# A change to a kernel

A Trainium2 kernel in raw Bass. Each change is traced through the code before it is run; then its result is given, and at the end why.

## The inputs

From the reference program:

~~~python
kernel_name = 'mk_decoder_preln_d1_seqx_r8_9f9217'
~~~

The reference program's inputs, by name, type and shape:

~~~text
x: float32 [128, 64, 128]
ctx_1024: float32 [128, 64, 128]
mask_Bx1xSxS2_bf0: bool [128, 1, 64, 64]
L0_attn_qkv_w: float32 [384, 128]
L0_attn_qkv_b: float32 [384]
L0_attn_out_w: float32 [128, 128]
L0_attn_out_b: float32 [128]
L0_xattn_wq_w: float32 [128, 128]
L0_xattn_wq_b: float32 [128]
L0_xattn_wk_w: float32 [128, 128]
L0_xattn_wk_b: float32 [128]
L0_xattn_wv_w: float32 [128, 128]
L0_xattn_wv_b: float32 [128]
L0_xattn_wo_w: float32 [128, 128]
L0_xattn_wo_b: float32 [128]
L0_xattn_ln_g: float32 [128]
L0_xattn_ln_b: float32 [128]
L0_ffn_centroids: float32 [8, 128]
L0_ffn_ln_g: float32 [8, 128]
L0_ffn_ln_b: float32 [8, 128]
L0_ffn_w1: float32 [8, 512, 128]
L0_ffn_b1: float32 [8, 512]
L0_ffn_w2: float32 [8, 128, 512]
L0_ffn_b2: float32 [8, 128]
~~~

## The kernel

This version passes the check below. Parts that the changes do not touch are left out, as marked.

~~~python
from contextlib import ExitStack
import numpy as np
import concourse.bass as bass
from concourse import mybir
FP32 = mybir.dt.float32
F32R = mybir.dt.float32r
BF16 = mybir.dt.bfloat16
I32 = mybir.dt.int32
U32 = mybir.dt.uint32
ALU = mybir.AluOpType
ACT = mybir.ActivationFunctionType
AX = mybir.AxisListType
P = 128
D = 128
H, HD = 16, 8
# ... lines 16 to 18 left out
E, F = 8, 512
FC = F // P
EPS = 1e-5
NEG = -1.0e30
RB = 8
# ... lines 24 to 32 left out
    def done(self, name):
        assert self.names[self.next] == name, (self.names[self.next], name)
        self.next = (self.next + 1) % len(self.names)
        return self.sem, 1
class Stage:
    def __init__(self, name, pieces, total, sem):
        self.piece = {}
        for p in pieces.split("|"):
            steps = Steps(sem(f"{name}_{p.split()[0]}"), p, total)
            self.piece.update({step: steps for step in p.split()})
    def done(self, name):
        return self.piece[name].done(name)
class Group:
    def __init__(self, c, it=None):
        self.c, self.it = c, it
        self.n = c if it is None else it * 2 + c
        self.half = c // 2 if it is None else it + c // 2
        self.par = c % 2
    def back(self, k):
        return Group(self.c - k, self.it)
    def within(self, total):
        return self.it is not None or 0 <= self.c < total
class Block:
    def __init__(self, c, it=None, step=0):
        self.c, self.it, self.step = c, it, step
        self.n = c if it is None else it * step + c
        self.half = c // 2 if it is None else it * (step // 2) + c // 2
        self.quarter = c // 4 if it is None else it * (step // 4) + c // 4
        self.turn = c // RB if it is None or step < RB else it * (step // RB) + c // RB
    def within(self, total):
        return self.it is not None or 0 <= self.c < total
    def on(self, k):
        return Block(self.c + k, self.it, self.step)
# ... lines 66 to 74 left out
def wait(eng, steps, n, name, alone=False):
    if isinstance(steps, Stage):
        steps = steps.piece[name]
    wait_for(eng, steps.sem, steps.at(n, name), alone)
def wait_dma(eng, sems, g, count=1):
    wait_for(eng, sems[g.par], (g.half + 1) * (16 * count))
def decoder_kernel(nc, x, ctx, mask, wself, wcross, bcol, brow, cent, w1t, lngb, b1c, w2t, b2r,
# ... lines 82 to 84 left out
    NT = T // P
    NG = NT // J
    CAP = T + P
    NBLK = NT + E
# ... lines 89 to 94 left out
    with es:
        def sb(name, shape, dt=FP32):
            return es.enter_context(nc.sbuf_tensor(name, shape, dt))
        def two(name, shape, dt=FP32):
            return [sb(f"{name}_{i}", shape, dt) for i in range(2)]
# ... lines 100 to 108 left out
        cf = sb("cf", [P, 4 * SQ + D + P + 4 + 4 + E + NT + P + NBLK])
# ... lines 110 to 114 left out
        identf = cf[:, o:o + P]
# ... lines 116 to 124 left out
        blkno = cf[:, o:o + NBLK]
# ... lines 126 to 137 left out
        w1 = sb("w1", [P, E, F])
# ... lines 139 to 144 left out
        xin = two("xin", [P, J, D])
        xn = two("xn", [P, J, D])
        xT = sb("xT", [P, TG])
        t1 = two("t1_", [P, TG])
        t2 = two("t2_", [P, TG])
# ... lines 150 to 155 left out
        qst = two("qst", [P, 4, TG], F32R)
        qex = sb("qex", [P, 4, 4, TG], F32R)
        kst = two("kst", [P, 4, 2 * J, P], F32R)
        qz = two("qz", [P, 2 * J, P], F32R)
        kex = two("kex", [P, 4, TG], F32R)
        vau = two("vau", [P, J, H, 32])
        mx = sb("mx", [P, J, H])
        mt = sb("mt", [P, J, 4, 2, 4], BF16)
        prob = two("prob", [P, 512])
        ot = sb("ot", [P, J, 4, 2, 2, 16])
        rd = sb("rd", [P, J, 4, 2, 2])
        on = sb("on", [P, J, 2, 2, 4, HD])
        ont = two("ont", [P, J, 2, 2, 32])
        xr = two("xr", [P, J, D])
        cin = two("cin", [P, J, D])
        cxT = sb("cxT", [P, TG])
        x1 = two("x1", [P, J, D])
# ... lines 173 to 178 left out
        r2s = two("r2s", [P, J, 2, D])
        y1 = sb("y1", [P, J, D])
        yn = sb("yn", [P, J, D])
        pay = two("pay", [P, J, ROW])
        xp = sb("xp", [P, J, D])
        xpT = sb("xpT", [P, TG])
        stat = {s: sb(f"stat_{s}", [P, J, 6]) for s in "LTURQ"}
        mv = {s: sb(f"mv_{s}", [P, J, 2]) for s in "LTURQ"}
        ve = {s: sb(f"ve_{s}", [P, J]) for s in "LTURQ"}
        rs = {s: sb(f"rs_{s}", [P, J]) for s in "LTURQ"}
        nb = {s: sb(f"nb_{s}", [P, J]) for s in "LTU"}
        rc = sb("rc", [P, J])
        rm = sb("rm", [P, J])
        mx8 = sb("mx8", [P, J, 8])
        ix8 = sb("ix8", [P, J, 8], U32)
        idf = sb("idf", [P, J])
        ohb = sb("ohb", [P, J, E], BF16)
        ea = sb("ea", [P, J])
        ea1 = sb("ea1", [P, J])
        cnt = sb("cnt", [P, E])
        rk = sb("rk", [P, J, E])
        slf = sb("slf", [P, J])
        sli = two("sli", [P, J], I32)
        ti = sb("ti", [P, E], I32)
        nbf = sb("nbf", [P, E])
        cum = sb("cum", [P, E])
        geb = sb("geb", [P, NBLK, E])
        gnb = sb("gnb", [P, NBLK, E])
        bex = sb("bex", [P, NBLK])
        bst = sb("bst", [P, NBLK])
        btf = sb("btf", [P, 2, NBLK])
        bti = sb("bti", [P, 2, NBLK], I32)
        pri = sb("pri", [P, E], I32)
        padt = sb("padt", [P, ROW])
        rb = [sb(f"rb{i}", [P, ROW]) for i in range(RB)]
        idi = [sb(f"idi{i}", [P, 1], I32) for i in range(4)]
# ... lines 215 to 227 stand in the diff
        pe_s = stage_steps("pe_scores_for_max", "s0 | s1 | s2 | s3 | m0 m1")
        pe_a = stage_steps("pe_attention", "s0 | s1 | s2 | s3 | p0 | p1 | p2 | p3")
        pe_t = stage_steps("pe_cross", "cT | out | KV | xT | gram | Q2 | R | o2")
        pe_r = stage_steps("pe_route", "xT | aff | rank")
        ac_l = stage_steps("act_norm_x", "n")
        ac_f = stage_steps("act_front", "xT | V0 V1 | qhi | z0 z1 | khi | x0 x1 x2 x3")
        ac_s = stage_steps("act_maxima", "m0 m1 | e1 e2 e3")
        ac_a = stage_steps("act_exp", "e0 | e1 | e2 | e3")
        ac_t = stage_steps("act_cross", "cT | k0 k1 v | n | xT | Q2 | R | z")
        ac_r = stage_steps("act_route", "xT | id ea")
        dv_l = stage_steps("dve_norm_x", "b0 b1 a0 a1")
        dv_f = stage_steps("dve_front", "q1 q2 | k1 k2")
        dv_s = stage_steps("dve_maxima", "m0 | m1 | m2 | m3 | hi lo | e0")
        dv_a = stage_steps("dve_attention", "ot | rd n0 n1 n2 n3 tr")
        dv_t = stage_steps("dve_cross", "x1 b0 b1 a0 a1 | mt | y0 y1 c0 c1 d0 d1")
        dv_r = stage_steps("dve_route", "b0 b1 a0 a1 | c p0 p1 | d0 d1 e0 e1 | cm B | "
                           "g0 g1 i0 i1 idm o0 o1 | al1 al | rk tot pr sl si")
        po_l = stage_steps("pool_norm_x", "eps pow mr nb")
        po_f = stage_steps("pool_front", "qf | qlo | kf | klo")
        po_t = stage_steps("pool_cross", "xb | eps pow mr nb | xnb x1b | eps2 pow2 mr2 nb2 | zg | x2")
        po_r = stage_steps("pool_route", "eps pow | eps2 pow2 | A R C")
        d_x = [sem(f"dma_x{i}") for i in range(2)]
        d_xr = [sem(f"dma_x_again{i}") for i in range(2)]
        d_c = [sem(f"dma_ctx{i}") for i in range(2)]
        d_q = [sem(f"dma_q_stack{i}") for i in range(2)]
        d_k = [sem(f"dma_k_stack{i}") for i in range(2)]
        d_s = [sem(f"dma_scatter{i}") for i in range(2)]
        d_const = sem("dma_constants")
        d_late = sem("dma_late_constants")
        d_mask = sem("dma_mask")
        d_weights = sem("dma_ffn_weights")
        d_pad = sem("dma_pad_rows")
        s_vec = sem("setup_vector")
        s_pool = sem("setup_pool")
        s_pe = sem("setup_tensor")
        s_tab = sem("block_table")
        s_part = sem("setup_bias_parts")
        s_pads = sem("pad_rows_known")
        s_gain = sem("gain_in_weights")
        s_b1 = sem("offset_in_bias")
        s_zero = sem("setup_vector_zeros")
        s_pz = sem("setup_pool_zeros")
        s_mask = sem("setup_mask")
        s_chain = sem("block_table_chain")
# ... lines 272 to 278 stand in the diff
            wait(eng, ffn[kind], n, kind)
        def wait_rows(eng, b):
            wait_for(eng, d_rb[b.c % RB], (b.turn + 1) * 16)
        def wait_out(eng, b):
            wait_for(eng, d_o[b.c % 4], b.quarter * 16)
        block = es.enter_context(nc.Block())
        DEPTH = 5
        FIRST, TOTAL = DEPTH + 2, NG + DEPTH
        QUIET = 2
        LOOPS = (NG - 1 - FIRST) // 2
        def stage(g, back, op, *args):
            if g.back(back).within(NG):
                op(g.back(back), *args)
        def rounds(eng, one, before_last=None, early=None):
            for i in range(FIRST):
                one(Group(i))
                if early:
                    early(i)
            with eng.Fori(0, LOOPS) as it:
                one(Group(FIRST, it))
                one(Group(FIRST + 1, it))
            for i in range(FIRST + 2 * LOOPS, TOTAL + 1):
                if i >= NG + QUIET - 1 and before_last:
                    before_last(i - (NG + QUIET - 1))
                one(Group(i))
        BANK = {
            "x_turned": bank[0],
            "queries": bank[0],
            "values": bank[0],
            "max_scores0": bank[0],
            "max_scores3": bank[0],
            "max_rows0": bank[0],
            "through_output": bank[0],
            "keys": bank[1],
            "max_scores2": bank[1],
            "max_rows1": bank[1],
            "scores3": bank[1],
            "max_scores1": bank[2],
            "ctx_turned": bank[2],
            "values_keys": bank[2],
            "x1_turned": bank[2],
            "x2_turned": bank[2],
            "affinities": bank[2],
            "cross_keys_values": bank[3],
            "scores2": bank[3],
            "cross_queries": bank[3],
            "scores0": bank[4],
            "weighted": bank[4],
            "projected": bank[4],
            "scores1": bank[5],
            "cross_output": bank[6],
            "ranks": bank[6],
# ... lines 331 to 333 left out
        def _(sp):
# ... lines 335 to 339 left out
            def late_loads(i):
# ... lines 341 to 348 left out
                if i < 4:
                    part = slice(i * E // 4, (i + 1) * E // 4)
                    sp.dma_start(w1[:, part, :], w1t[:, part, :]).then_inc(d_weights, 16)
                    sp.dma_start(w2[:, part, :, :], w2t[:, part, :, :]).then_inc(d_weights, 16)
            def load_x(g):
                wait(sp, ac_l, g.n - 2, "n")
                sp.dma_start(xin[g.par][:, :, :],
                             x_rows[bass.ds(g.n * TG, TG), :].rearrange("(j p) d -> p j d", j=J)
                             ).then_inc(d_x[g.par], 16)
            def load_again(g):
                wait(sp, dv_t, g.n - 2, "x1")
                sp.dma_start(xr[g.par][:, :, :],
                             x_rows[bass.ds(g.n * TG, TG), :].rearrange("(j p) d -> p j d", j=J)
                             ).then_inc(d_xr[g.par], 16)
                wait(sp, pe_t, g.n - 2, "cT")
                sp.dma_start(cin[g.par][:, :, :],
                             c_rows[bass.ds(g.n * TG, TG), :].rearrange("(j p) d -> p j d", j=J)
                             ).then_inc(d_c[g.par], 16)
            def stack_q(g):
                if g.it is None and g.n == 0:
                    sp.wait_ge(s_vec, 1)
                    sp.wait_ge(s_pool, 1)
                wait(sp, dv_s, g.n - 2, "e0")
# ... lines 372 to 378 left out
            def stack_k(g):
                if g.it is None and g.n == 0:
# ... lines 381 to 398 left out
            for e in range(E // 2):
                at = nc.sync.value_load(pri[0:1, e:e + 1], min_val=0, max_val=(e + 1) * CAP - P)
                sp.dma_start(rows[bass.ds(at, P), :], padt[:, :]).then_inc(d_pad, 16)
# ... lines 402 to 405 left out
            def fetch(b):
                wait_b(sp, "pool_id", b.n - RB)
                wait_b(sp, "dve_yo", b.n - RB)
                at = nc.sync.value_load(bti[0:1, 1, bass.ds(b.n, 1)], min_val=0, max_val=E * CAP)
                sp.dma_start(rb[b.c % RB][:, :], rows[bass.ds(at, P), :]).then_inc(d_rb[b.c % RB], 16)
            for c in range(RB):
                fetch(Block(c))
            with nc.sync.Fori(1, NBLK // RB) as it:
                for u in range(RB):
                    fetch(Block(u, it, RB))
            for i in range(4):
                sp.wait_ge(d_o[i], 16 * NBLK // RB)
        @block.tensor
        def _(pe):
            mm, tr = nc.tensor.matmul, nc.tensor.transpose
            pe.wait_ge(d_const, 16 * N_CONST)
            pe.wait_ge(s_vec, 2)
            mm(M[0][:, 0:D], bvx[:, :], WO, start=True, stop=True).then_inc(s_pe, 1)
            BEFORE = {
# ... lines 425 to 454 left out
                "cross_keys_values": [(ac_t, "Q2", -2), (ac_a, "e2", -1), (ac_t, "v", -1)],
                "scores2": [(ac_t, "v", 0), (ac_t, "Q2", -2), (ac_a, "e2", -1)],
                "cross_queries": [(ac_a, "e2", 1), (ac_t, "v", 1), (ac_t, "Q2", -1)],
                "scores0": [(dv_t, "x1", -1), (dv_a, "ot", -1), (ac_a, "e0", -1)],
                "weighted": [(ac_a, "e0", 0), (dv_t, "x1", -1), (dv_a, "ot", -1)],
                "projected": [(dv_a, "ot", 0), (ac_a, "e0", 0), (dv_t, "x1", -1)],
                "scores1": [(ac_a, "e1", -1)],
# ... lines 462 to 464 left out
            def free(g, use):
                for stage, name, ahead in BEFORE[use] if g.it is None else BEFORE[use][:1]:
                    wait(pe, stage, g.n + ahead, name)
            def x_turned(g):
                wait(pe, ac_l, g.n, "n")
                free(g, "x_turned")
                for j in range(J):
                    last = tr(BANK["x_turned"][:, j * P:(j + 1) * P], xn[g.par][:, j, :], identf)
                last.then_inc(*pe_f.done("xT"))
            def queries(g):
                wait(pe, ac_f, g.n, "xT")
                free(g, "queries")
                for i, w in enumerate((WQ, WQR)):
                    last = mm(BANK["queries"][:, i * TG:(i + 1) * TG], w, xT[:, :], start=True, stop=True)
                last.then_inc(*pe_f.done("QQ"))
            def keys(g):
                wait(pe, ac_f, g.n, "xT")
                free(g, "keys")
                for i, w in enumerate((WK, WKR)):
                    last = mm(BANK["keys"][:, i * TG:(i + 1) * TG], w, xT[:, :], start=True, stop=True)
                last.then_inc(*pe_f.done("KK"))
            def values(g):
                wait(pe, ac_f, g.n, "xT")
                free(g, "values")
                for j in range(J):
                    last = mm(BANK["values"][:, j * D:(j + 1) * D], xT[:, j * P:(j + 1) * P], WV,
                              start=True, stop=True)
                last.then_inc(*pe_f.done("V"))
            def max_scores(g, k):
# ... lines 494 to 497 left out
                mm(bank_[:, :], ident_b[:, :], negq_b[:, :], start=True, stop=False)
                for j in range(J):
                    for b in range(2):
                        q = 2 * j + b
                        last = mm(bank_[:, 256 * j:256 * j + 256], qz[g.par][strip, q, :],
# ... lines 503 to 505 left out
            def max_rows(g):
                wait(pe, dv_s, g.n, "lo")
                for i in range(2):
                    free(g, f"max_rows{i}")
                    for h_ in range(2):
                        for j in range(J):
                            last = mm(BANK[f"max_rows{i}"][96:104, (2 * h_ + j) * P:(2 * h_ + j + 1) * P],
# ... lines 513 to 515 left out
            def scores(g, k):
                j, c = k // 2, k % 2
                if k == 0:
                    wait_dma(pe, d_k, g, 12)
                    wait(pe, dv_s, g.n, "e0")
# ... lines 521 to 523 left out
                mm(bank_[:, :], ident_b[:, :], negk_b[:, :], start=True, stop=False)
                for r_ in range(2):
                    for b in range(2):
                        q = 2 * j + b
                        last = mm(bank_[:, 256 * r_:256 * r_ + 256], kst[g.par][:, 2 * c + r_, q, :],
# ... lines 529 to 531 left out
            def weighted(g, k):
# ... lines 533 to 537 left out
                for i in range(8):
# ... lines 539 to 541 left out
                    last = mm(o_, vau[g.par][:, j, h, :], prob[k % 2][:, i * SQ:(i + 1) * SQ],
                              start=True, stop=True, tile_position=(0, 32 * (h // 4)))
                last.then_inc(*pe_a.done(f"p{k}"))
            def ctx_turned(g):
                wait_dma(pe, d_c, g)
                free(g, "ctx_turned")
                for j in range(J):
                    last = tr(BANK["ctx_turned"][:, j * P:(j + 1) * P], cin[g.par][:, j, :], identf)
                last.then_inc(*pe_t.done("cT"))
            def projected(g):
                wait(pe, dv_a, g.n, "tr")
                free(g, "projected")
                for j in range(J):
                    last = mm(BANK["projected"][:, j * D:(j + 1) * D],
# ... lines 556 to 558 left out
            def x1_turned(g):
                wait(pe, ac_t, g.n, "n")
                free(g, "x1_turned")
                for j in range(J):
                    last = tr(BANK["x1_turned"][:, j * P:(j + 1) * P], xn1[:, j, :], identf)
                last.then_inc(*pe_t.done("xT"))
            def cross_keys_values(g):
                wait(pe, ac_t, g.n, "cT")
                free(g, "cross_keys_values")
                for j in range(J):
                    o_ = BANK["cross_keys_values"][:, j * 256:(j + 1) * 256]
                    mm(o_, ones_b[:, :], bkv[:, :], start=True, stop=False)
                    last = mm(o_, cxT[:, j * P:(j + 1) * P], wc[:, 1:3, :], start=False, stop=True)
                last.then_inc(*pe_t.done("KV"))
            def cross_queries(g):
                wait(pe, ac_t, g.n, "xT")
                free(g, "cross_queries")
                mm(BANK["cross_queries"][:, 0:TG], wc[:, 0, :], xT1[:, :], start=True, stop=True
                   ).then_inc(*pe_t.done("Q2"))
            def values_keys(g):
                wait(pe, ac_t, g.n, "v")
                free(g, "values_keys")
                for j in range(J):
                    last = mm(BANK["values_keys"][:, j * 256:(j + 1) * 256], v2[:, j, :], k2[:, j, :, :],
                              start=True, stop=True)
                last.then_inc(*pe_t.done("gram"))
            def through_output(g):
                wait(pe, dv_t, g.n, "mt")
                free(g, "through_output")
                for j in range(J):
                    for b in range(2):
                        last = mm(BANK["through_output"][:, (2 * j + b) * D:(2 * j + b + 1) * D],
                                  mt2[:, j, b, :], wc[:, 3, :], start=True, stop=True)
                last.then_inc(*pe_t.done("R"))
            def cross_output(g):
# ... lines 594 to 596 left out
                for j in range(J):
                    last = mm(BANK["cross_output"][:, j * 256:(j + 1) * 256], q2[:, j * P:(j + 1) * P],
                              r2s[g.par][:, j, :, :], start=True, stop=True)
                last.then_inc(*pe_t.done("o2"))
            def x2_turned(g):
                wait(pe, dv_r, g.n, "p1")
                free(g, "x2_turned")
                for j in range(J):
                    last = tr(BANK["x2_turned"][:, j * P:(j + 1) * P], xp[:, j, :], identf)
                last.then_inc(*pe_r.done("xT"))
            def affinities(g):
                wait(pe, ac_r, g.n, "xT")
                free(g, "affinities")
                for j in range(J):
                    last = mm(BANK["affinities"][:, j * E:(j + 1) * E], xpT[:, j * P:(j + 1) * P], cT[:, :],
                              start=True, stop=True)
                last.then_inc(*pe_r.done("aff"))
            def ranks(g):
# ... lines 615 to 617 left out
                for j in range(J + 1):
                    for i in range(min(j + 1, J)):
                        last = mm(bank_[:, j * E:(j + 1) * E], tri_b[:, :] if i == j else ones_b[:, :],
                                  ohb[:, i, :], start=i == 0, stop=i == min(j, J - 1))
                last.then_inc(*pe_r.done("rank"))
            def expert_offsets(part):
# ... lines 624 to 630 left out
                for e in range(part * count, min(E, (part + 1) * count)):
                    for c in range(FC):
                        last = mm(BANK["scores1"][:, e * FC + c:e * FC + c + 1],
                                  w1[:, e, c * P:(c + 1) * P], gb[:, 1, e:e + 1], start=True, stop=True)
# ... lines 635 to 638 left out
                stage(g, 2, through_output)
                stage(g, 2, weighted, 3)
                stage(g, 3, cross_queries)
                stage(g, 1, max_rows)
                stage(g, 1, ctx_turned)
                stage(g, 3, cross_output)
                stage(g, 0, x_turned)
                stage(g, 4, x2_turned)
                stage(g, 0, queries)
                stage(g, 0, keys)
                stage(g, 2, projected)
                stage(g, 0, values)
                stage(g, 1, cross_keys_values)
                stage(g, 4, affinities)
                stage(g, 1, scores, 0)
                stage(g, 1, scores, 1)
                stage(g, 0, max_scores, 0)
                stage(g, 4, ranks)
                stage(g, 0, max_scores, 1)
                stage(g, 0, max_scores, 2)
                stage(g, 1, scores, 2)
                stage(g, 0, max_scores, 3)
                stage(g, 1, weighted, 0)
                stage(g, 1, values_keys)
                stage(g, 1, weighted, 1)
                stage(g, 1, scores, 3)
                stage(g, 2, x1_turned)
            rounds(nc.tensor, one, expert_offsets)
            wait(pe, dv_r, NG - 1, "tot")
            def expert(b):
                return nc.tensor.value_load(bti[0:1, 0, bass.ds(b.n, 1)], min_val=0, max_val=E - 1)
            def transposed(b):
# ... lines 671 to 691 stand in the diff
                wait_b(pe, "dve_relu", b.n)
                wait_b(pe, "dve_yb", b.n - 1)
                for c in range(FC):
                    last = mm(M[1][:, 0:D], hT[u][:, c, :], w2[:, bass.ds(e, 1), c, :],
                              start=c == 0, stop=c == FC - 1)
                last.then_inc(*ffn["pe_y"].done("pe_y"))
# ... lines 698 to 716 stand in the diff
            transposed(Block(1))
# ... lines 718 to 724 stand in the diff
            def norm_x(g):
                wait(ac, po_l, g.n, "nb")
                wait(ac, pe_f, g.n - 2, "xT")
                for j in range(J):
                    last = act(xn[g.par][:, j, :], xin[g.par][:, j, :], ACT.Identity,
                               bias=nb["L"][:, j:j + 1], scale=rs["L"][:, j:j + 1])
                last.then_inc(*ac_l.done("n"))
            def x_turned(g):
                wait(ac, pe_f, g.n, "xT")
                wait(ac, pe_f, g.n - 1, "QQ")
                wait(ac, pe_f, g.n - 1, "KK")
                wait(ac, pe_f, g.n - 1, "V")
                cp(xT[:, :], BANK["x_turned"][:, 0:TG]).then_inc(*ac_f.done("xT"))
            def values(g):
                wait(ac, pe_f, g.n, "V")
                wait(ac, pe_a, g.n - 2, "p3")
                for b in range(2):
                    cp(vau[g.par][64 * b:64 * b + 64, :, :, 16 * b:16 * b + HD],
                       BANK["values"][64 * b:64 * b + 64, 0:TG].rearrange("p (j h d) -> p j h d", j=J, h=H)
                       ).then_inc(*ac_f.done(f"V{b}"))
            def q_high(g):
                wait(ac, po_f, g.n, "qf")
                wait_dma(ac, d_q, g.back(1), 12)
                cp(qhi[:, :], qf[:, :]).then_inc(*ac_f.done("qhi"))
            def q_padded(g):
                wait(ac, po_f, g.n, "qf")
                wait(ac, pe_s, g.n - 2, "s3")
                qd = qz[g.par][:, :, :].rearrange("p (j b) (c q) -> p j b c q", b=2, c=2)
                qs_ = qf[:, :].rearrange("p (j b q) -> p j b q", j=J, b=2)
                for b in range(2):
                    cp(qd[:, :, b, b, :], qs_[:, :, b, :]).then_inc(*ac_f.done(f"z{b}"))
            def k_high(g):
                wait(ac, po_f, g.n, "kf")
                wait_dma(ac, d_k, g.back(1), 12)
                diag = khi[:, :, :].rearrange("p (j b) (c k) -> p j b c k", b=2, c=2)
                for b in range(2):
                    last = cp(diag[:, :, b, b, :],
# ... lines 762 to 769 left out
            def max_rows(g):
                wait_dma(ac, d_q, g, 12)
                wait(ac, ac_s, g.n - 2, "e3")
                wait(ac, dv_s, g.n - 2, "e0")
                for i in range(2):
                    wait(ac, pe_s, g.n, f"m{i}")
                    cp(qst[g.par][96:104, 2 * i:2 * i + 2, :].rearrange("p r t -> p (r t)"),
# ... lines 777 to 790 left out
            def ctx_turned(g):
                wait(ac, pe_t, g.n, "cT")
                wait(ac, pe_t, g.n - 1, "KV")
                cp(cxT[:, :], BANK["ctx_turned"][:, 0:TG]).then_inc(*ac_t.done("cT"))
            def cross_keys_values(g):
# ... lines 796 to 798 left out
                for b in range(2):
                    rows_ = slice(64 * b, 64 * b + 64)
                    cp(k2[rows_, :, b, :], kv[rows_, :, 0, :]).then_inc(*ac_t.done(f"k{b}"))
                cp(v2[:, :, :], kv[:, :, 1, :]).then_inc(*ac_t.done("v"))
# ... lines 803 to 810 left out
            def x1_turned(g):
                wait(ac, pe_t, g.n, "xT")
                wait(ac, pe_t, g.n - 1, "Q2")
                cp(xT1[:, :], BANK["x1_turned"][:, 0:TG]).then_inc(*ac_t.done("xT"))
# ... lines 815 to 819 left out
            def through_output(g):
                wait(ac, pe_t, g.n, "R")
                wait(ac, pe_t, g.n - 2, "o2")
                cp(r2s[g.par][:, :, :, :].rearrange("p j b d -> p (j b d)"), BANK["through_output"][:, :]
# ... lines 824 to 831 left out
            def x2_turned(g):
                wait(ac, pe_r, g.n, "xT")
                wait(ac, pe_r, g.n - 1, "aff")
                cp(xpT[:, :], BANK["x2_turned"][:, 0:TG]).then_inc(*ac_r.done("xT"))
            def exp_affinity(g):
                wait(ac, po_t, g.n, "x2")
                cp(pay[g.par][:, :, C_ID], tokid[:, bass.ds(g.n * J, J)]).then_inc(*ac_r.done("id"))
# ... lines 839 to 850 left out
                stage(g, 1, q_by_head)
                stage(g, 4, x2_turned)
                stage(g, 0, q_high)
                stage(g, 0, q_padded)
                stage(g, 0, values)
                stage(g, 0, k_by_head)
                stage(g, 0, k_high)
                stage(g, 1, cross_keys_values)
                stage(g, 1, exp, 0)
                stage(g, 1, exp, 1)
                stage(g, 2, norm_x1)
                stage(g, 3, norm_y)
                stage(g, 4, exp_affinity)
                stage(g, 1, exp, 2)
            ac.wait_ge(d_const, 16 * N_CONST)
            ac.wait_ge(s_vec, 1)
            ac.wait_ge(s_pool, 1)
            rounds(nc.scalar, one)
            ac.wait_ge(d_late, 16 * N_LATE)
            ac.wait_ge(s_pe, 2)
            for e in range(E):
                last = act(w1[:, e, :], w1[:, e, :], ACT.Copy, scale=gb[:, 0, e:e + 1])
            last.then_inc(s_gain, 1)
            ac.wait_ge(s_pads, 1)
            for e in range(E // 2, E):
                at = nc.scalar.value_load(pri[0:1, e:e + 1], min_val=0, max_val=(e + 1) * CAP - P)
                ac.dma_start(rows[bass.ds(at, P), :], padt[:, :]).then_inc(d_pad, 16)
            ac.wait_ge(s_tab, 1)
            ac.wait_ge(s_b1, 1)
            def turned(b):
                wait_b(ac, "pe_xT", b.n)
                wait_b(ac, "pe_h", b.n - 2)
# ... lines 883 to 889 stand in the diff
                               bias=b1[:, bass.ds(e, 1), c])
# ... lines 891 to 910 stand in the diff
            def stats(stage, n, src, key, b, a):
                for j in range(J):
                    v.bn_stats(stat[key][:, j, :], src(j)).then_inc(*stage.done(f"{b}{j}"))
                wait(dv, stage, n, f"{b}1", alone=True)
                for j in range(J):
                    v.bn_aggr(mv[key][:, j, :], stat[key][:, j, :]).then_inc(*stage.done(f"{a}{j}"))
            def stats_x(g):
                wait(dv, po_l, g.n - 1, "nb")
                wait(dv, dv_l, g.n - 1, "a1")
                wait_dma(dv, d_x, g)
                stats(dv_l, g.n, lambda j: xin[g.par][:, j, :], "L", "b", "a")
            def rotate_q(g):
                wait(dv, pe_f, g.n, "QQ")
                wait(dv, po_f, g.n - 1, "qf")
                for i, buf in enumerate((t1, t2)):
                    v.scalar_tensor_tensor(
                        buf[0][:, :].rearrange("p (s t) -> p s t", t=SQ),
                        BANK["queries"][:, i * TG:(i + 1) * TG].rearrange("p (s t) -> p s t", t=SQ),
                        bc[:, i:i + 1], rope[i].unsqueeze(1).broadcast_to((P, 2 * J, SQ)), ALU.add, ALU.mult
                    ).then_inc(*dv_f.done(f"q{i + 1}"))
            def rotate_k(g):
                wait(dv, pe_f, g.n, "KK")
                wait(dv, po_f, g.n - 1, "kf")
                for i, buf in enumerate((t1, t2)):
                    v.scalar_tensor_tensor(
                        buf[1][:, :].rearrange("p (s t) -> p s t", t=SQ),
                        BANK["keys"][:, i * TG:(i + 1) * TG].rearrange("p (s t) -> p s t", t=SQ),
                        bc[:, 2 + i:3 + i], rope[2 + i].unsqueeze(1).broadcast_to((P, 2 * J, SQ)),
                        ALU.add, ALU.mult).then_inc(*dv_f.done(f"k{i + 1}"))
            def row_max(g, k):
                wait(dv, pe_s, g.n, f"s{k}")
                wait(dv, dv_s, g.n - 1, "lo")
# ... lines 943 to 955 left out
            def q_by_head(g):
                wait(dv, ac_s, g.n, "m1")
                wait(dv, pe_a, g.n - 1, "s3")
                v.tensor_scalar(qex[:, :, 0, :], qst[g.par][:, :, :].bitcast(FP32),
                                own4s[:, 0:1], None, ALU.mult).then_inc(*dv_s.done("e0"))
# ... lines 961 to 965 left out
            def divide(g):
# ... lines 967 to 969 left out
                wait(dv, dv_a, g.n - 1, "tr")
                for j in range(J):
                    for b in range(2):
                        v.tensor_tensor(
                            on[:, j, b, :, :, :], ot[:, j, :, :, b, 0:HD].rearrange("p g q d -> p q g d"),
# ... lines 975 to 978 left out
                v.transpose(ont[g.par][:, :, :, :, :].rearrange("p j b q t -> p (j b q t)"),
                            on[:, :, :, :, :, :].rearrange("p j b q g d -> p (j b q g d)")
                            ).then_inc(*dv_a.done("tr"))
# ... lines 982 to 1018 left out
                v.scalar_tensor_tensor(rc[:, :], mv["R"][:, :, 0], -1.0, rs["R"][:, :],
                                       ALU.mult, ALU.mult).then_inc(*dv_r.done("c"))
# ... lines 1021 to 1023 left out
                    v.tensor_scalar(xp[:, j, :], pay[g.par][:, j, 0:D], rs["R"][:, j:j + 1], rc[:, j:j + 1],
                                    ALU.mult, ALU.add).then_inc(*dv_r.done(f"p{j}"))
# ... lines 1026 to 1117 left out
            v.tensor_copy(ident_b[:, :], identf)
# ... lines 1119 to 1129 left out
            v.tensor_scalar(bkv[:, :], part[0][:, :], identf[:, 0:1], None, ALU.mult).then_inc(s_part, 1)
            for i in range(1, 3):
                dv.wait_ge(s_part, 4 + i)
                v.scalar_tensor_tensor(bkv[:, :], part[i][:, :], identf[:, i:i + 1], bkv[:, :],
# ... lines 1134 to 1136 left out
            v.tensor_tensor(BO, M[0][:, 0:D], BO, ALU.add).then_inc(s_vec, 1)
# ... lines 1138 to 1148 left out
            dv.wait_ge(s_pool, 1)
            rounds(nc.vector, one, early=penalties)
            cs = [0]
            def link(ins):
                cs[0] += 1
                ins.then_inc(s_chain, 1)
                dv.wait_ge(s_chain, cs[0])
            wait(dv, dv_r, NG - 1, "tot")
            v.tensor_copy(pri[:, :], cnt[:, :]).then_inc(s_pads, 1)
            link(v.scalar_tensor_tensor(nbf[:, :], iota8, -float(CAP), cnt[:, :], ALU.mult, ALU.add))
            link(v.tensor_scalar(nbf[:, :], nbf[:, :], float(P - 1), None, ALU.add))
            link(v.tensor_copy(ti[:, :], nbf[:, :]))
            link(v.tensor_scalar(ti[:, :], ti[:, :], 7, None, ALU.logical_shift_right))
            link(v.tensor_copy(nbf[:, :], ti[:, :]))
            link(v.tensor_copy(cum[:, :], nbf[:, :]))
            for e in range(1, E):
                link(v.tensor_tensor(cum[:, e:e + 1], cum[:, e - 1:e], cum[:, e:e + 1], ALU.add))
            link(v.tensor_tensor(geb[:, :, :], blkno.unsqueeze(2).broadcast_to((P, NBLK, E)),
                                 cum[:, :].unsqueeze(1).broadcast_to((P, NBLK, E)), ALU.is_ge))
            link(v.tensor_tensor(gnb[:, :, :], geb[:, :, :],
                                 nbf[:, :].unsqueeze(1).broadcast_to((P, NBLK, E)), ALU.mult))
            link(v.tensor_reduce(bex[:, :], geb[:, :, :], AX.X, ALU.add))
            link(v.tensor_reduce(bst[:, :], gnb[:, :, :], AX.X, ALU.add))
            link(v.tensor_tensor(bst[:, :], blkno, bst[:, :], ALU.subtract))
            link(v.tensor_scalar(bst[:, :], bst[:, :], float(P), None, ALU.mult))
            link(v.scalar_tensor_tensor(bst[:, :], bex[:, :], float(CAP), bst[:, :], ALU.mult, ALU.add))
            link(v.tensor_scalar(btf[:, 1, :], bst[:, :], float(E * CAP), None, ALU.min))
            link(v.tensor_scalar(btf[:, 0, :], bex[:, :], float(E - 1), None, ALU.min))
            v.tensor_copy(bti[:, :, :], btf[:, :, :]).then_inc(s_tab, 1)
            def rows_in(b):
                q = b.c % RB
                wait_rows(dv, b)
                wait_b(dv, "pe_xT", b.n - 2)
# ... lines 1182 to 1195 stand in the diff
                                           b1[:, bass.ds(e, 1), c], 0.0, ALU.add, ALU.max)
                last.then_inc(*ffn["dve_relu"].done("dve_relu"))
            def finish(b, e):
                u, q = b.c % 2, b.c % RB
                wait_b(dv, "pe_y", b.n)
                v.tensor_tensor(yb[u][:, :], M[1][:, 0:D], b2[:, bass.ds(e, 1), :], ALU.add
                                ).then_inc(*ffn["dve_yb"].done("dve_yb"))
                wait_b(dv, "dve_yb", b.n)
                wait_b(dv, "pool_base", b.n)
                wait_out(dv, b)
                v.scalar_tensor_tensor(yo[b.c % 4][:, :], yb[u][:, :], rb[q][:, C_AL:C_AL + 1], bs[q][:, :],
                                       ALU.mult, ALU.add).then_inc(*ffn["dve_yo"].done("dve_yo"))
# ... lines 1208 to 1227 stand in the diff
                            b1[:, :, :].rearrange("p e c -> p (e c)"), ALU.add).then_inc(s_b1, 1)
            dv.wait_ge(s_b1, 1)
            for c in range(3):
                rows_in(Block(c))
# ... lines 1232 to 1238 stand in the diff
            def inv_std(stage, n, key, tail=""):
                v.tensor_scalar(ve[key][:, :], mv[key][:, :, 1], EPS, None, ALU.add
                                ).then_inc(*stage.done("eps" + tail))
                wait(po, stage, n, "eps" + tail)
                v.tensor_tensor(rs[key][:, :], ve[key][:, :], half[:, :], ALU.pow
                                ).then_inc(*stage.done("pow" + tail))
            def offset(stage, n, key, tail=""):
                wait(po, stage, n, "pow" + tail)
                v.tensor_tensor(nb[key][:, :], mv[key][:, :, 0], rs[key][:, :], ALU.mult
                                ).then_inc(*stage.done("mr" + tail))
                wait(po, stage, n, "mr" + tail)
                v.tensor_scalar(nb[key][:, :], nb[key][:, :], -1.0, None, ALU.mult
                                ).then_inc(*stage.done("nb" + tail))
            def std_x(g):
                wait(po, dv_l, g.n, "a1")
                wait(po, ac_l, g.n - 1, "n")
                inv_std(po_l, g.n, "L")
                offset(po_l, g.n, "L")
            def q_sum(g):
                wait(po, dv_f, g.n, "q2")
                wait(po, po_f, g.n - 1, "qlo")
                wait(po, ac_f, g.n - 1, "z1")
                wait(po, ac_f, g.n - 1, "qhi")
                v.tensor_tensor(qf[:, :], t1[0][:, :], t2[0][:, :], ALU.add).then_inc(*po_f.done("qf"))
            def q_low(g):
                wait(po, ac_f, g.n, "qhi")
                wait_dma(po, d_q, g.back(1), 12)
                v.tensor_tensor(qlo[:, :], qf[:, :], qhi[:, :].bitcast(FP32), ALU.subtract
                                ).then_inc(*po_f.done("qlo"))
            def k_sum(g):
                wait(po, dv_f, g.n, "k2")
                wait(po, po_f, g.n - 1, "klo")
                wait(po, ac_f, g.n - 1, "x3")
# ... lines 1272 to 1319 left out
            def std_norm(g):
                wait(po, dv_r, g.n, "e1")
# ... lines 1322 to 1324 left out
            def row_scalars(g):
                px = pay[g.par]
                if g.it is None and g.n == 0:
# ... lines 1328 to 1331 left out
                v.tensor_tensor(px[:, :, C_A], rs["R"][:, :], rs["Q"][:, :], ALU.mult
                                ).then_inc(*po_r.done("A"))
                v.tensor_scalar(px[:, :, C_R], rs["R"][:, :], 1.0, None, ALU.add
                                ).then_inc(*po_r.done("R"))
                v.tensor_tensor(px[:, :, C_C], rc[:, :], pen[:, bass.ds(g.n * J, J)], ALU.add
                                ).then_inc(*po_r.done("C"))
            def scatter_rows(g):
# ... lines 1339 to 1343 left out
                for j in range(J):
                    v.indirect_dma_start(
                        out=rows, out_offset=bass.IndirectOffsetOnAxis(ap=sli[g.par][:, j:j + 1], axis=0),
# ... lines 1347 to 1378 left out
            def step(b):
                u, q = b.c % 2, b.c % RB
                wait_rows(po, b)
                wait_b(po, "dve_yo", b.n - RB)
                v.tensor_scalar(bs[q][:, :], rb[q][:, 0:D], rb[q][:, C_R:C_R + 1], rb[q][:, C_C:C_C + 1],
                                ALU.mult, ALU.add).then_inc(*ffn["pool_base"].done("pool_base"))
                wait_out(po, b)
                v.tensor_copy(idi[b.c % 4][:, :], rb[q][:, C_ID:C_ID + 1]).then_inc(*ffn["pool_id"].done("pool_id"))
            def scatter(b):
# ... lines 1388 to 1390 left out
                v.indirect_dma_start(
                    out=o_rows, out_offset=bass.IndirectOffsetOnAxis(ap=idi[b.c % 4][:, 0:1], axis=0),
                    in_=yo[b.c % 4][:, :], in_offset=None, bounds_check=T - 1, oob_is_err=False
                ).then_inc(d_o[b.c % 4], 16)
            step(Block(0))
            for c in range(RB):
                step(Block(c + 1))
                scatter(Block(c))
            with nc.gpsimd.Fori(1, NBLK // RB - 1) as it:
                for u in range(RB):
                    step(Block(u + 1, it, RB))
                    scatter(Block(u, it, RB))
            for c in range(NBLK - RB, NBLK):
                if c + 1 < NBLK:
                    step(Block(c + 1))
                scatter(Block(c))
# ... lines 1407 to 1468 left out
~~~

## The check

Each version is built for the chip and then run in the instruction-level simulator with its race detector on. The run must end, and the outputs must be finite and agree with the reference within bounds. A version can fail by a data race, a semaphore race, a deadlock, NaN or inf, wrong values, a read of memory that it has not written, or a refusal by the build. The simulator fills memory that was never written with NaN and refuses most reads of bytes that still belong to an earlier tile.

## Change 1, to the kernel above

~~~diff
--- before.py
+++ after.py
@@ -215,13 +215,13 @@
         xh = two("xh", [P, D])
         bs = [sb(f"bs{i}", [P, D]) for i in range(RB)]
         xhT = two("xhT", [P, P])
-        hs = two("hs", [P, F])
+        w1b = two("w1b", [P, F])
         hT = two("hT", [P, FC, P])
         yb = two("yb", [P, D])
         yo = [sb(f"yo{i}", [P, D]) for i in range(4)]
         bank = [es.enter_context(nc.psum_tensor(f"bank{i}", [P, 512], FP32)) for i in range(8)]
-        M, B1 = bank[0:3], bank[3:5]
-        HT = [[M[2], bank[5]], [bank[6], bank[7]]]
+        M = bank[0:2]
+        HT = [bank[2:4], bank[6:8]]
         def stage_steps(name, pieces):
             return Stage(name, pieces, NG, sem)
         pe_f = stage_steps("pe_front", "xT | QQ | KK | V")
@@ -272,7 +272,7 @@
         d_rb = [sem(f"dma_rows{i}") for i in range(RB)]
         d_o = [sem(f"dma_out{i}") for i in range(4)]
         ffn = {k: Steps(sem(f"ffn_{k}"), k, NBLK) for k in
-               ("pe_xT", "pe_h", "pe_hT", "pe_y", "act_xT", "act_relu", "dve_xh", "dve_h", "dve_relu",
+               ("pe_xT", "pe_h", "pe_y", "act_xT", "act_w1", "act_relu", "dve_xh", "dve_relu",
                 "dve_yb", "dve_yo", "pool_base", "pool_id")}
         Waits.passed = sem("waits_passed")
         def wait_b(eng, kind, n):
@@ -671,21 +671,16 @@
                 wait_b(pe, "dve_xh", b.n)
                 wait_b(pe, "act_xT", b.n - 1)
                 tr(M[0][:, 0:P], xh[b.c % 2][:, :], identf).then_inc(*ffn["pe_xT"].done("pe_xT"))
-            def hidden(b, e):
+            def hidden(b):
                 u = b.c % 2
                 wait_b(pe, "act_xT", b.n)
-                wait_b(pe, "dve_h", b.n - 2)
-                mm(B1[u][:, :], xhT[u][:, :], w1[:, bass.ds(e, 1), :], start=True, stop=True
-                   ).then_inc(*ffn["pe_h"].done("pe_h"))
-            def turned(b):
-                u = b.c % 2
-                wait_b(pe, "dve_h", b.n)
+                wait_b(pe, "act_w1", b.n)
                 wait_b(pe, "act_relu", b.n - 2)
                 wait_b(pe, "dve_relu", b.n - 2)
                 for c in range(FC):
-                    last = tr(HT[u][c // 2][:, (c % 2) * P:(c % 2 + 1) * P], hs[u][:, c * P:(c + 1) * P],
-                              identf)
-                last.then_inc(*ffn["pe_hT"].done("pe_hT"))
+                    last = mm(HT[u][c // 2][:, (c % 2) * P:(c % 2 + 1) * P], w1b[u][:, c * P:(c + 1) * P],
+                              xhT[u][:, :], start=True, stop=True)
+                last.then_inc(*ffn["pe_h"].done("pe_h"))
             def second(b, e):
                 u = b.c % 2
                 wait_b(pe, "act_relu", b.n)
@@ -698,19 +693,15 @@
             pe.wait_ge(s_gain, 1)
             pe.wait_ge(s_tab, 1)
             def steps(blocks):
-                e = expert(blocks[0])
                 for b in blocks:
                     if b.within(NBLK):
-                        hidden(b, e)
+                        hidden(b)
                     if b is blocks[0]:
-                        e2, e1 = (expert(b.on(k)) if b.on(k).within(NBLK) else None for k in (-2, -1))
+                        e1 = expert(b.on(-1)) if b.on(-1).within(NBLK) else None
                     if b.on(-1).within(NBLK):
-                        turned(b.on(-1))
-                    if b.on(-2).within(NBLK):
-                        second(b.on(-2), e2)
-                    e2, e1, e = e1, e, None
-                    if b is not blocks[-1] and b.on(1).within(NBLK):
-                        e = expert(b.on(1))
+                        second(b.on(-1), e1)
+                    if b is not blocks[-1] and b.within(NBLK):
+                        e1 = expert(b)
                     if b.on(2).within(NBLK):
                         transposed(b.on(2))
             transposed(Block(0))
@@ -718,7 +709,7 @@
             steps([Block(c) for c in range(RB)])
             with nc.tensor.Fori(1, NBLK // RB - 1) as it:
                 steps([Block(u, it, RB) for u in range(RB)])
-            steps([Block(c) for c in range(NBLK - RB, NBLK + 2)])
+            steps([Block(c) for c in range(NBLK - RB, NBLK + 1)])
         @block.scalar
         def _(ac):
             act, cp = nc.scalar.activation, nc.scalar.copy
@@ -883,7 +874,7 @@
                 cp(xhT[b.c % 2][:, :], M[0][:, 0:P]).then_inc(*ffn["act_xT"].done("act_xT"))
             def relu(b, e):
                 u = b.c % 2
-                wait_b(ac, "pe_hT", b.n)
+                wait_b(ac, "pe_h", b.n)
                 wait_b(ac, "pe_y", b.n - 2)
                 for c in range(2):
                     last = act(hT[u][:, c, :], HT[u][0][:, c * P:(c + 1) * P], ACT.Relu,
@@ -891,20 +882,33 @@
                 last.then_inc(*ffn["act_relu"].done("act_relu"))
             def expert(b):
                 return nc.scalar.value_load(bti[0:1, 0, bass.ds(b.n, 1)], min_val=0, max_val=E - 1)
+            def stage_w1(b, e):
+                u = b.c % 2
+                wait_b(ac, "pe_h", b.n - 2)
+                cp(w1b[u][:, :], w1[:, bass.ds(e, 1), :].rearrange("p e f -> p (e f)")
+                   ).then_inc(*ffn["act_w1"].done("act_w1"))
             def steps(blocks):
-                e = expert(blocks[0].on(-1)) if blocks[0].on(-1).within(NBLK) else None
+                e0 = e1 = None
+                if blocks[0].c >= 1:
+                    e0, e1 = expert(blocks[0]), expert(blocks[0].on(1))
+                else:
+                    e0, e1 = expert(blocks[0]), expert(blocks[0].on(1))
+                    stage_w1(blocks[0], e0)
+                    stage_w1(blocks[0].on(1), e1)
                 for b in blocks:
-                    if b.on(-1).within(NBLK):
-                        relu(b.on(-1), e)
-                    e = expert(b) if b is not blocks[-1] and b.within(NBLK) else None
+                    e2 = expert(b.on(2)) if b.on(2).within(NBLK) else None
+                    relu(b, e0)
                     if b.on(2).within(NBLK):
+                        stage_w1(b.on(2), e2)
                         turned(b.on(2))
+                    e0, e1 = e1, e2
+            ac.wait_ge(s_gain, 1)
             turned(Block(0))
             turned(Block(1))
             steps([Block(c) for c in range(RB)])
             with nc.scalar.Fori(1, NBLK // RB - 1) as it:
                 steps([Block(u, it, RB) for u in range(RB)])
-            steps([Block(c) for c in range(NBLK - RB, NBLK + 1)])
+            steps([Block(c) for c in range(NBLK - RB, NBLK)])
         @block.vector
         def _(dv):
             v = nc.vector
@@ -1182,14 +1186,9 @@
                 v.tensor_scalar(xh[b.c % 2][:, :], rb[q][:, 0:D], rb[q][:, C_A:C_A + 1],
                                 rb[q][:, C_B:C_B + 1], ALU.mult, ALU.add
                                 ).then_inc(*ffn["dve_xh"].done("dve_xh"))
-            def hidden(b):
+            def relu(b, e):
                 u = b.c % 2
                 wait_b(dv, "pe_h", b.n)
-                wait_b(dv, "pe_hT", b.n - 2)
-                v.tensor_copy(hs[u][:, :], B1[u][:, :]).then_inc(*ffn["dve_h"].done("dve_h"))
-            def relu(b, e):
-                u = b.c % 2
-                wait_b(dv, "pe_hT", b.n)
                 wait_b(dv, "pe_y", b.n - 2)
                 for c in range(2, FC):
                     last = v.tensor_scalar(hT[u][:, c, :], HT[u][1][:, (c - 2) * P:(c - 1) * P],
@@ -1208,20 +1207,20 @@
             def expert(b):
                 return nc.vector.value_load(bti[0:1, 0, bass.ds(b.n, 1)], min_val=0, max_val=E - 1)
             def steps(blocks):
+                e1 = e0 = None
                 for b in blocks:
-                    if b.within(NBLK):
-                        hidden(b)
                     if b.on(3).within(NBLK):
                         rows_in(b.on(3))
                     if b is blocks[0]:
-                        e2, e1 = (expert(b.on(k)) if b.on(k).within(NBLK) else None for k in (-2, -1))
+                        e1 = expert(b.on(-1)) if b.on(-1).within(NBLK) else None
+                        e0 = expert(b)
+                    if b.within(NBLK):
+                        relu(b, e0)
                     if b.on(-1).within(NBLK):
-                        relu(b.on(-1), e1)
-                    if b.on(-2).within(NBLK):
-                        finish(b.on(-2), e2)
-                    e2, e1 = e1, None
-                    if b is not blocks[-1] and b.within(NBLK):
-                        e1 = expert(b)
+                        finish(b.on(-1), e1)
+                    e1, e0 = e0, None
+                    if b is not blocks[-1] and b.on(1).within(NBLK):
+                        e0 = expert(b.on(1))
             dv.wait_ge(d_late, 16 * N_LATE)
             dv.wait_ge(s_pe, 2)
             v.tensor_tensor(b1[:, :, :].rearrange("p e c -> p (e c)"), BANK["scores1"][:, 0:E * FC],
@@ -1232,7 +1231,7 @@
             steps([Block(c) for c in range(RB)])
             with nc.vector.Fori(1, NBLK // RB - 1) as it:
                 steps([Block(u, it, RB) for u in range(RB)])
-            steps([Block(c) for c in range(NBLK - RB, NBLK + 2)])
+            steps([Block(c) for c in range(NBLK - RB, NBLK + 1)])
         @block.gpsimd
         def _(po):
             v = nc.gpsimd
~~~

### Trace

1. The diff, hunk by hunk.
   - Buffers: `hs` becomes `w1b`, same `[P, F]` pair. `M` is banks 0 and 1; `HT` is banks 2, 3 (u=0) and 6, 7 (u=1). `B1` goes.
   - Semaphores: `pe_hT` and `dve_h` go, `act_w1` comes.
   - PE functions: the old matmul plus four transposes become four matmuls with `w1b[u]` stationary and `xhT[u]` moving, counted by `pe_h`.
   - PE `steps`: the pipeline is one block shorter, and the last list ends at `NBLK + 1`.
   - ACT: `relu` waits on `pe_h`. New `stage_w1`, a rewritten `steps`, a wait on `s_gain`, and a last list ending at `NBLK`.
   - DVE: `hidden` goes, `relu(b)` moves one block earlier, and the last list ends at `NBLK + 1`.

2. Space and shapes. `w1b` is 512 fp32 per partition, twice, exactly what `hs` took. Each matmul has K = 128 (D), 128 stationary columns `w1b[u][:, c*P:(c+1)*P]` and 128 moving columns, so the output is [f, row] at 128 fp32 columns, half a bank. That is the layout that `act(hT[u][:, c, :], HT[u][0][:, c*P:...])` expects. Each is its own start/stop group, so clearing bits in the bank harms no unfinished sum. The operands are legal.

3. Are banks shared between engines? `HT[u][0]` is read by ACT, `HT[u][1]` by DVE, in different banks. PE rewrites them after `wait_b(pe, "act_relu", b.n - 2)` and `wait_b(pe, "dve_relu", b.n - 2)`. `M[0]` serves `pe_xT` and `M[1]` serves `second`; banks 0 and 1 never meet HT. Bank 5, which holds the `b1` offsets, is no longer in the FFN set at all. Closed.

4. Is `xhT` safe now that `hs` is gone? `turned(b)` on ACT keeps `wait_b(ac, "pe_h", b.n - 2)`, and `pe_h` is now attached to the last matmul reading `xhT[u]`. The Trainium skill states that matmuls complete in program order, so the last increment covers all four. Closed.

5. `hT` and the second matmul. `relu` on both engines waits `pe_y, b.n - 2` before overwriting `hT[u]`. `second(b)` waits `act_relu` (line in the diff context) and `dve_relu` for b. DVE's first trip is rows_in(3), relu(0); the second is rows_in(4), relu(1), finish(0). The last list reaches c = NBLK, where only finish(NBLK-1) runs. Its expert variables: at blocks[0] `e1 = expert(-1)` where it exists and `e0 = expert(b)`, then each shifts by one. The pairing is right.

6. Is there a cycle at the start? ACT: turned(0), turned(1), stage_w1(0), stage_w1(1), relu(0). PE: transposed(0), transposed(1) (after act_xT of 0), hidden(0), transposed(2). `turned(0)` needs pe_xT 0 only. relu(0) needs pe_h 0, already fed. stage_w1(2) needs pe_h 0, turned(2) needs pe_xT 2, which PE issues after hidden(0). PE second(0) follows hidden(1). In general ACT at b needs nothing of PE later than transposed(b+2), which stands behind second(b-1), and that needs relu(b-1). No cycle.

7. Who writes `w1b` before the first read? `stage_w1(0)` runs after `ac.wait_ge(s_gain, 1)`, which orders the scaled `w1`; `hidden(0)` waits `act_w1` 0. `w1` itself was loaded long before. Fine for the first list.

8. Now `stage_w1` in each call of ACT `steps`. The prologue tests `if blocks[0].c >= 1:`, otherwise it calls `stage_w1(blocks[0], e0)` and `stage_w1(blocks[0].on(1), e1)`. For the first list `[Block(c) for c in range(RB)]`, c = 0, so 0 and 1 are staged: needed. For the last list, c = NBLK-8 ≥ 1: no staging, correct since the preceding call's `b.on(2)` did it. For the loop the list is `[Block(u, it, RB) for u in range(RB)]`, so blocks[0].c = 0, with only `n = it*8 + 0`. Does the test see that this is not the first block? It looks at `.c`, not at `.it`, so the else branch is taken in the loop body.

9. Run trip it = 1. The first list's u = 6 has already executed `stage_w1(Block 8)` into w1b[0] (Block(8).c is 8, parity 0), and u = 7 `stage_w1(9)` into w1b[1]. With one increment per staging, `act_w1` then stands at 10. The loop prologue executes `stage_w1` for n = 8 and n = 9 again: `wait_b(ac, "pe_h", b.n - 2)` asks only that blocks 6 and 7 were multiplied. Then `cp(w1b[0], ...)` writes w1b[0] once more.

10. What of PE's read of w1b[0] for block 8? `hidden(8)` waits `act_xT` 8, `act_w1` 8, and the relus of 6. The ninth increment came from u = 6's staging; act_xT 8 came from the `turned(8)` right behind it. relu 6 is earlier still. PE's order there is hidden(7), second(6), transposed(9), hidden(8). ACT's order after turned(8) is relu(7), stage_w1(9), turned(9), then the repeated stage_w1(8). turned(9) waits pe_xT 9 and pe_h 7, neither of which reaches hidden(8). So the repeated write and the matmuls reading the same 512 columns have no order in either direction, and in time they fall side by side: both become ready just after transposed(9).

11. Could equal bytes excuse it? The copy is of the same expert's weights, so the bytes do not change, but two accesses with a write among them remain unordered and the race detector judges accesses. The repeated stage_w1(9) against hidden(9) has the same gap.

12. Does the loop body run at all? `LOOPS = (NG - 1 - FIRST) // 2` with FIRST = 7 needs NG ≥ 8 to be non-negative. The bank views `256*j` over 512 columns give J = 2, so NT ≥ 16 and NBLK = NT + 8 ≥ 24. `Fori(1, NBLK // RB - 1)` then has at least one trip.

13. Further effects. Each trip adds 10 instead of 8 to `act_w1`, so later waits on it are met two blocks early; `act_xT`, issued right behind each of the body's stagings on the same engine, covers that for those stagings. The `done` assertion has a single name and does not object to the surplus. All these increments come from ACT in queue order, so this is a weaker candidate for a semaphore complaint. How the left-out `Steps.at` treats counts in the loop is unseen, but surplus increments only loosen waits.

14. Weighing: operands, banks, pipeline starts and ends hold. The repeated staging in the ACT loop happens on every trip, and its write of w1b[0] has no order against hidden(8). Surplus counting is second. The forecast is a data race on `w1b` at the first loop trip.

Verdict before the run: it fails with a data race (chance of passing: 4 in 100).

### Result

The version failed with a data race.

~~~text
RaceCondition: Single-core race (core 0)
WRITE(w1b_0) without proper synchronization with prior op READ(w1b_0) which is PE instruction #3816, but this WRITE is only synchronized with PE instructions through #3815.
Prior Instruction I-3878 :  PE Matmult wait:S[ffn_dve_relu]>=R[PE_tmp_3874] out=[dt.float32@bank2_set:[[512, 128], [1, 128]]] in=[dt.float32@xhT_0_set:[[128, 128], [1, 128]], dt.float32@w1b_0_set:[[512, 128], [1, 128]]] start_tensor_calc=True stop_tensor_calc=True tile_size=(128, 128) tile_position=(0, 0) 
Current Instruction I-6173 : ACT TensorCopy out=[dt.float32@w1b_0_set:[[512, 128], [1, 512]]] in=[dt.float32@w1_set:R[Activation_tmp_6178][[4096, 128], [1, 512]]]  update:S[ffn_act_w1]++1
~~~

## Trying a fix

Steps 8 to 10 found this: ACT's write I-6173 of `w1b_0` fits the loop prologue's repeated `stage_w1(8)`. It is ordered through PE #3815, likely `transposed(9)`, and not after #3816, `hidden(8)`'s first matmul I-3878. Only the true first list may stage there.

~~~diff
--- before.py
+++ after.py
@@ -890,5 +890,5 @@
             def steps(blocks):
                 e0 = e1 = None
-                if blocks[0].c >= 1:
+                if blocks[0].it is not None or blocks[0].c >= 1:
                     e0, e1 = expert(blocks[0]), expert(blocks[0].on(1))
                 else:
~~~

With `it` tested, the loop body only reloads its two expert numbers, and every block is staged once: 0 and 1 in the first prologue, each later one by `b.on(2)`, after `pe_h` of the block that last read the buffer. `act_w1` then counts one per block, so `hidden` waits exactly. Waits that the surplus had loosened now bind, but ACT stages two blocks ahead. A fault hidden in left-out wait code is the remaining risk. Chance of passing: 88 in 100.

The patched version passed the check.

The run confirms that the race is gone once the loop stages each block once; the patched version was not run on a chip. The patch cures the fault and gives up neither an overlap nor a part of the change. The forecast's "the loop body only reloads its two expert numbers" fits just the body's prologue: the body still runs `relu`, `stage_w1` and `turned`. Its "waits exactly" guesses at the left-out `Steps.at`.

## Why change 1 failed

A write to a buffer needs an order after its earlier reads, and the Trainium skill's overview says that engines synchronize only through semaphores. Before the change PE read `w1` directly, and DVE wrote `hs[u]` once per block after `wait_b(dv, "pe_hT", b.n - 2)`, so no prologue wrote it again.

On a chip the first repeat likely rewrites equal bytes, but the surplus counts loosen later `act_w1` waits; harm there is not run.

The trace in hindsight. The forecast was right, and steps 8 to 10 decided it. Step 13's "Each trip adds 10 instead of 8" recounts correctly: two in the prologue, eight in the body. Its "two blocks early" holds for the first trip, since the surplus grows by two with each trip, and its "surplus increments only loosen waits" leaned on the left-out `Steps.at`. Step 12 rested on J = 2, inferred from column widths.

Step 2 is wrong in one number: 128 fp32 columns are a quarter of a 512-column bank, and the two chunks that share a bank fill half of it; its conclusion stands. The failing run shows that the detector objects to the repeated write, although by step 11 its bytes equal those already there. The patched version removes the repeat and the surplus `act_w1` counts together, so whether the counts would fail alone stays open.

To carry over. When a pipeline prologue is placed inside a function called both for the unrolled head and for a hardware loop's body, check that its first-block test tells the loop body from the head, as the patch does with `it`; a test of `.c` alone cannot, because the body's first block has `.c` 0 on every trip.
